# A change to a kernel

A Trainium2 kernel in raw Bass. Each change is traced through the code before it is run; then its result is given, and at the end why.

## The inputs

The reference program's inputs, by name, type and shape:

~~~text
x: float32 [8, 256, 128]
ctx_1024: float32 [8, 256, 128]
L0_attn_W_qkv: float32 [384, 128]
L0_attn_b_qkv: float32 [384]
L0_attn_W_out: float32 [128, 128]
L0_attn_b_out: float32 [128]
L0_xattn_Wq: float32 [128, 128]
L0_xattn_bq: float32 [128]
L0_xattn_Wk: float32 [128, 128]
L0_xattn_bk: float32 [128]
L0_xattn_Wv: float32 [128, 128]
L0_xattn_bv: float32 [128]
L0_ffn_scores: float32 [512, 8]
L0_ffn_expert_weights: float32 [512, 2]
L0_ffn_top_experts: int32 [512, 2]
L0_ffn_w1: float32 [128, 1024]
L0_ffn_w2: float32 [1024, 128]
L1_attn_W_qkv: float32 [384, 128]
L1_attn_b_qkv: float32 [384]
L1_xattn_Wq: float32 [128, 128]
L1_xattn_bq: float32 [128]
L1_xattn_Wk: float32 [128, 128]
L1_xattn_bk: float32 [128]
L1_xattn_Wv: float32 [128, 128]
L1_xattn_bv: float32 [128]
L1_xattn_Wo: float32 [128, 128]
L1_xattn_bo: float32 [128]
L1_ffn_routing_token: float32 [128]
L1_ffn_gamma_l: float32 [128]
L1_ffn_w1_l: float32 [64, 128]
L1_ffn_b1_l: float32 [64]
L1_ffn_w2_l: float32 [128, 64]
L1_ffn_b2_l: float32 [128]
L1_ffn_gamma_h: float32 [128]
L1_ffn_w1_h: float32 [512, 128]
L1_ffn_b1_h: float32 [512]
L1_ffn_w2_h: float32 [128, 512]
L1_ffn_b2_h: float32 [128]
~~~

## The kernel

This version passes the check below. Parts that the changes do not touch are left out, as marked.

~~~python
import concourse.bass as bass
from concourse import mybir
from contextlib import ExitStack
import numpy as np
fp32 = mybir.dt.float32
bf16 = mybir.dt.bfloat16
int32 = mybir.dt.int32
ALU = mybir.AluOpType
ACT = mybir.ActivationFunctionType
AX = mybir.AxisListType
B, S, D = 8, 256, 128
P = 128
NT = S // P
H, DH = 16, 8
HP = H // 2
# ... lines 16 to 21 left out
NG = H // G
EPS = 1e-5
L = 4
FT = 4
NF = 8
# ... lines 27 to 42 stand in the diff
def build(nc, t):
    ctx = ExitStack()
    with ctx:
        def sb(name, shape, dt=fp32):
            return ctx.enter_context(nc.sbuf_tensor(name + "_sb", shape, dt))
        def ps(name, shape, dt=fp32):
            return ctx.enter_context(nc.psum_tensor(name, shape, dt))
        def sem(name):
            return ctx.enter_context(nc.semaphore(name))
        x_all = sb("x_all", [P, B * NT, D])
        ctxT = sb("ctxT", [P, B * S])
        ident = sb("ident", [P, P])
        ident_bf = sb("ident_bf", [P, P], bf16)
        minus_half = sb("minus_half", [P, FT])
# ... lines 57 to 77 left out
        den_inv = sb("den_inv", [P, H, 2])
# ... lines 79 to 95 left out
        f_hT = probT[:, :, :, :].rearrange("p h t q -> p (h t q)").rearrange("p (f q) -> p f q", f=NF)
        f_w1 = sb("f_w1", [P, NF, P])
        f_w2 = sb("f_w2", [P, NF, D])
# ... lines 99 to 111 stand in the diff
        d_b1 = sb("d_b1", [P, NC])
# ... lines 113 to 123 stand in the diff
        s_row = row()
        shifted = row()
        e_row = row()
        k_inv = sb("k_inv", [B, S])
        min_junk = row()
# ... lines 129 to 133 left out
        at_one = row()
        n_at_one = sb("n_at_one", [B, 1])
        place = row()
# ... lines 137 to 144 stand in the diff
        s2_ps = [ps(f"s2_ps{i}", [P, NT, S]) for i in range(2)]
        pv_ps = [ps("pv_ps", [P, 2, S]), s1_ps[2]]
        prep_ps = ps("prep_ps", [P, 2, S])
        out_ps = ps("out_ps", [P, 512])
        prep_bf = prep_ps[:, :, :].bitcast(bf16)
        x_in = [sem(f"x_in{i}") for i in range(4)]
        w_in, w_cross_in, w_rest_in, b_rest_in = sem("w_in"), sem("w_cross_in"), sem("w_rest_in"), sem("b_rest_in")
        ctx_in = [sem(f"ctx_in{i}") for i in range(2)]
        kv_psum, kv_copied, v_ctx_ready = sem("kv_psum"), sem("kv_copied"), sem("v_ctx_ready")
        ones_ready, stack_clear = sem("ones_ready"), sem("stack_clear")
        filled = [sem(f"filled{i}") for i in range(3)]
        v_aug_ready, pool_const = sem("v_aug_ready"), sem("pool_const")
        stats_ready, mv_ready, rstd_step, rstd_ready, xn_ready = (
            sem("stats_ready"), sem("mv_ready"), sem("rstd_step"), sem("rstd_ready"), sem("xn_ready"))
        xnT_psum, xnT_ready, qk_psum, qk_ready = sem("xnT_psum"), sem("xnT_ready"), sem("qk_psum"), sem("qk_ready")
        part1_ready, rest_ready, parts_ready = sem("part1_ready"), sem("rest_ready"), sem("parts_ready")
        v_psum, v_ready = sem("v_psum"), sem("v_ready")
        bv_ready, fold_psum, bias_folded = sem("bv_ready"), sem("fold_psum"), sem("bias_folded")
        stacked, first_keys = [sem(f"stacked{i}") for i in range(3)], sem("first_keys")
        s1_psum, max_ready, maxT_psum, maxT_ready = sem("s1_psum"), sem("max_ready"), sem("maxT_psum"), sem("maxT_ready")
        max_in = [[sem(f"max_in{i}{hf}") for hf in range(2)] for i in range(3)]
        s2_psum, exp_ready, pv_psum, uT_ready = sem("s2_psum"), sem("exp_ready"), sem("pv_psum"), sem("uT_ready")
        u_psum, inv_ready, o_ready = sem("u_psum"), sem("inv_ready"), sem("o_ready")
        oT_psum, oT_ready, y_psum = sem("oT_psum"), sem("oT_ready"), sem("y_psum")
        biased, x_ready = sem("biased"), sem("x_ready")
        causal_step = sem("causal_step")
        sc_psum, mask_step, negmax1_ready, bias_ready, prob_ready = (
            sem("sc_psum"), sem("mask_step"), sem("negmax1_ready"), sem("bias_ready"), sem("prob_ready"))
        probT_psum, probT_ready, o1_psum, inv1_ready, x_mid = (
            sem("probT_psum"), sem("probT_ready"), sem("o1_psum"), sem("inv1_ready"), sem("x_mid"))
        f_in, f_stats_ready, f_mv_ready, f_rstd_ready, f_xn_ready = (
# ... lines 176 to 187 stand in the diff
            sem("weight_ready"), sem("w_psum"), sem("w_ready"), sem("x_final"))
        out_done = [sem(f"out_done{i}") for i in range(4)]
# ... lines 190 to 203 left out
        def v_count(n):
            return n + 1 if n < B else max(B, n + 1 - B)
# ... lines 206 to 208 left out
            return [n for n in (i + d, i + d + 1) if n - i == d + (n >= 3 * B) and in_middle(n)]
        FFN_STEP = B + 5
# ... lines 211 to 217 stand in the diff
            return n % B if n < 2 * B else (n + FT // NT) % B
        def tiles(n):
            return slice(NT * batch(n), NT * batch(n) + NT)
        def last_tiles(b):
            return tiles(3 * B + b)
# ... lines 223 to 229 left out
        def up_bank(c):
            return (s1_ps if c < NC else s2_ps)[c % 2][:, :, :].rearrange("p t q -> p (t q)")
        def heavy_bank(b):
            return s1_ps[b % 2][:, 0, :].rearrange("p (t d) -> p t d", d=D)
        def light_bank(b):
            return (prep_ps, out_ps2)[b % 2][:, 0, :].rearrange("p (t d) -> p t d", d=D)
        def split(eng, m):
# ... lines 237 to 244 left out
            eng.tensor_tensor(rest[:, :, :], qkf[:, u], parts[:, u, :, 0, :], ALU.subtract).then_inc(rest_ready, 1)
            eng.tensor_tensor(parts[:, u, :, 1, :], qkf[:, u], parts[:, u, :, 0, :], ALU.subtract).then_inc(rest_ready, 1)
            eng.wait_ge(rest_ready, 2 * n + 2)
            eng.tensor_tensor(parts[:, u, :, 2, :], rest[:, :, :], parts[:, u, :, 1, :], ALU.subtract).then_inc(parts_ready, 1)
            eng.wait_ge(parts_ready, n + 1)
        @block.sync
        def _(sp):
            def load_x(c):
                tiles = slice(4 * c, 4 * c + 4)
                sp.dma_start(x_all[:, tiles, :], t["x"].rearrange("b (t p) d -> p (b t) d", p=P)[:, tiles, :]).then_inc(x_in[c], 16)
# ... lines 255 to 301 left out
            for c in range(4):
                sp.wait_ge(x_final, 4 * c + 4)
                two = slice(last_tiles(2 * c).start, last_tiles(2 * c + 1).stop)
                sp.dma_start(t["out"].rearrange("b (t p) d -> p (b t) d", p=P)[:, two, :], x_all[:, two, :]).then_inc(out_done[c], 16)
# ... lines 306 to 308 left out
        def _(pool):
            pool.memset(ident[:, :], 0.0).then_inc(pool_const, 1)
            pool.memset(minus_half[:, :], -0.5).then_inc(pool_const, 1)
            pool.wait_ge(pool_const, 2)
            pool.affine_select(out=ident[:, :], in_=ident[:, :], compare_op=ALU.not_equal, fill=1.0, base=0,
                               pattern=[[-1, P]], channel_multiplier=1).then_inc(pool_const, 1)
            pool.wait_ge(pool_const, 3)
            pool.tensor_copy(ident_bf[:, :], ident[:, :]).then_inc(pool_const, 1)
            pool.memset(causal[:, :], 0.0).then_inc(causal_step, 1)
            pool.wait_ge(causal_step, 1)
            pool.affine_select(out=causal[:, :], in_=causal[:, :], compare_op=ALU.is_ge, fill=-1e30, base=0,
                               pattern=[[-1, P]], channel_multiplier=1).then_inc(causal_step, 1)
# ... lines 321 to 323 left out
            def rstd_step_(n):
# ... lines 325 to 328 left out
                pool.tensor_tensor(rstd[:, u, :], rstd[:, u, :], minus_half[:, 0:NT], ALU.pow).then_inc(rstd_ready, 1)
            def add_bias(m):
# ... lines 331 to 334 left out
                x2 = x_all[:, tiles(n), :]
                pool.tensor_tensor(x2, x2, b_vo[:, l, 1:2, :].broadcast_to([P, NT, D]), ALU.add).then_inc(biased, 1)
# ... lines 337 to 340 left out
            def v_ctx_bias(b):
                if b == 0:
# ... lines 343 to 367 stand in the diff
                pool.wait_ge(f_rstd_ready, 1)
# ... lines 369 to 374 stand in the diff
                            f_rstd_step()
                for n in range(lo, lo + B):
# ... lines 377 to 382 left out
                    elif 2 <= n < B or n >= B + AHEAD_C:
                        rstd_step_(item(n))
# ... lines 385 to 390 stand in the diff
                        v_ctx_bias(2 * (n - 3))
# ... lines 392 to 397 stand in the diff
                pool.tensor_tensor(h2, h2, d_b2[:, 0:1, :].broadcast_to([P, NT, D]), ALU.add).then_inc(heavy_ready, 1)
        @block.scalar
        def _(act):
            def exps(n, h):
                c = H * n + h
                act.wait_ge(s2_psum, c + 1)
                if c >= 8:
                    act.wait_ge(pv_psum, c // G - 1)
                act.activation(probT[:, c % 8], s2_ps[c % 2][:, :, :], ACT.Exp, scale=DH ** -0.5).then_inc(exp_ready, 1)
            def xnT_copy(n):
                bank = pv_ps[0] if in_middle(n) else prep_ps
                act.wait_ge(xnT_psum, n + 1)
                if n >= 2:
                    if (n - 2) // B == 1:
                        act.wait_ge(qk_psum, n - 1)
                    else:
                        act.wait_ge(v_psum, v_count(n - 2))
# ... lines 415 to 441 left out
            def u_copy(n):
                act.wait_ge(pv_psum, NG * n + NG)
                if n >= 2:
                    act.wait_ge(u_psum, n - 1)
                act.activation(uT[:, n % 2], pv_ps[0][:, :, :], ACT.Copy).then_inc(uT_ready, 1)
# ... lines 447 to 460 left out
            def xrT_copy(b):
                act.wait_ge(xrT_psum, b + 1)
                act.activation(xrT[:, S * b:S * b + S], prep_ps[:, 0, :], ACT.Copy).then_inc(xrT_ready, 1)
            def hidden(q, f):
                c = NC * q + f
                act.wait_ge(d_h_psum, c + 1)
                if q >= 2:
                    act.wait_ge(d_y_psum, 4 * (q - 1))
                act.activation(d_hT[:, q % 2, f, :], up_bank(c), ACT.Gelu, bias=d_b1[:, f:f + 1]).then_inc(d_h_ready, 1)
            def oT_copy(n):
                act.wait_ge(oT_psum, n + 1)
                if n >= 2:
                    act.wait_ge(y_psum, n - 1)
                act.activation(oT[:, n % 2, :], out_ps[:, 0:S], ACT.Copy).then_inc(oT_ready, 1)
# ... lines 475 to 505 left out
            for lo in MANY:
                if lo == B:
                    for i in range(B, 3 * B + 1):
# ... lines 509 to 520 left out
                        else:
                            if B <= i - 1 < 3 * B:
                                probT_copy(i - 1)
                            if i == B:
                                u_copy(B - 1)
# ... lines 526 to 528 left out
                                softmax_exps(i)
                            for n in ahead(i, 2):
# ... lines 531 to 549 stand in the diff
                            max_copy(i, 1)
                        if h == 4 and has(i, lo):
# ... lines 552 to 554 left out
                        for _ in range(KV_AT.get(i, ()).count(h)):
# ... lines 556 to 565 left out
                        if h == 11 and has(i - 1, lo):
                            oT_copy(i - 1)
                        if h == 15 and x is not None and has(i + 3, lo):
                            v_copy(i + 3)
                        if h == 0 and lo == B and has(i - 3, lo):
                            xrT_copy(i - 3 - B)
            def shift_exp(j):
                act.wait_ge(shifted_ready, j + 1)
                act.activation(e_row[:, :], shifted[:, :], ACT.Exp).then_inc(e_ready, 1)
            def branch_copies(q):
                for b in (2 * q, 2 * q + 1):
                    act.wait_ge(d_y_psum, 2 * b + 1)
# ... lines 578 to 594 stand in the diff
            dve.memset(one_rows[:, :], 1.0).then_inc(ones_ready, 1)
            def prepare_v_aug(slots, count):
# ... lines 597 to 600 left out
            def ln_stats(n):
# ... lines 602 to 604 left out
                if l == 1:
                    dve.wait_ge(x_ready, n - B + 1)
# ... lines 607 to 612 left out
                for k in range(NT):
                    dve.bn_stats(stats[:, u, k, :], x_all[:, tiles(n).start + k, :]).then_inc(stats_ready, 1)
# ... lines 615 to 627 left out
            def v_copy_ahead(m):
                n = item(m)
                dve.wait_ge(v_psum, v_count(n))
# ... lines 631 to 645 left out
            def normalise(n):
                u = n % 2
                dve.wait_ge(u_psum, n + 1)
                if n >= 2:
                    dve.wait_ge(oT_psum, n - 1)
                strips = out_ps[:, :].rearrange("p (j e) -> p j e", e=32)
                dve.reciprocal(den_inv[:, :, :], strips[:, :, DH:2 * UW:UW]).then_inc(inv_ready, 1)
                dve.wait_ge(inv_ready, n + 1)
                dve.tensor_tensor(o_tok[:, u].rearrange("p t (j s d) -> p (t j) s d", s=2, d=DH),
                                  strips[:, :, 0:2 * UW].rearrange("p j (s e) -> p j s e", e=UW)[:, :, :, 0:DH],
                                  den_inv[:, :, :].unsqueeze(3).broadcast_to([P, H, 2, DH]), ALU.mult).then_inc(o_ready, 1)
            def residual(n):
                dve.wait_ge(y_psum, n + 1)
                dve.wait_ge(biased, n + 1)
                x2 = x_all[:, tiles(item(n)), :]
                dve.tensor_tensor(x2, out_ps[:, 0:S].rearrange("p (t d) -> p t d", d=D), x2, ALU.add).then_inc(x_ready, 1)
# ... lines 662 to 669 left out
            def softmax_bias(n):
# ... lines 671 to 688 left out
                dve.tensor_scalar(negbias[:, r % 2, :], negbias_raw[:, r % 2, :], D ** -0.5, None,
                                  ALU.mult).then_inc(bias_ready, 1)
# ... lines 691 to 701 left out
            def f_norm_stats():
                dve.wait_ge(x_mid, FT // NT)
                for k in range(FT):
                    dve.bn_stats(f_stats[:, k, :], x_all[:, k, :]).then_inc(f_stats_ready, 1)
# ... lines 706 to 708 left out
            def f_apply():
                dve.wait_ge(f_rstd_ready, 2)
                for k in range(FT):
                    dve.tensor_scalar(f_xn[:, k, :], x_all[:, k, :], f_mv[:, k, 0:1], f_rstd[:, k:k + 1],
                                      ALU.subtract, ALU.mult).then_inc(f_xn_ready, 1)
                dve.wait_ge(f_in, 48)
                dve.tensor_tensor(f_wsum[:, :], f_ew[:, :, 0], f_ew[:, :, 1], ALU.add).then_inc(f_wsum_ready, 1)
            def f_residual(k):
# ... lines 717 to 719 left out
                dve.scalar_tensor_tensor(out=x_all[:, k, :], in0=out_ps[:, S:S + D], scalar=f_wsum[:, k:k + 1],
                                         in1=x_all[:, k, :], op0=ALU.mult, op1=ALU.add).then_inc(f_x, 1)
            def z_norm_stats(b):
                dve.wait_ge(x_ready, B + b + 1)
                for k in range(NT):
                    dve.bn_stats(z_stats[:, b % 2, k, :], x_all[:, last_tiles(b).start + k, :]).then_inc(z_stats_ready, 1)
# ... lines 726 to 753 stand in the diff
                dve.tensor_scalar(d_w1[:, NC - 1, :], d_w1[:, NC - 1, :], gamma[:, 1:2], D ** 0.5, ALU.mult, ALU.mult).then_inc(d_folded, 1)
                dve.memset(ones[:, :], 1.0).then_inc(s_row_ready, 1)
                dve.memset(k_inv[:, :], 1.0 / KEFF).then_inc(s_row_ready, 1)
                dve.memset(level[:, 0:1], S / KEFF * float(np.exp(LEVEL0))).then_inc(chain, 1)
            for lo in MANY:
                if lo == B:
                    fold_gamma()
                    for i in range(B, 3 * B + 1):
                        if i == B:
                            normalise(B - 1)
# ... lines 764 to 786 left out
                for i in steps_of(lo):
                    x = prepared(i, lo)
                    for h in range(H):
# ... lines 790 to 802 left out
                        if h == 4 and has(i - 1, lo):
                            normalise(i - 1)
# ... lines 805 to 811 left out
                        if h == 15 and has(i - 1, lo):
                            residual(i - 1)
                        if lo == B and has(i - 2, lo):
# ... lines 815 to 823 stand in the diff
            dve.tensor_reduce(shift[:, :], s_row[:, :], axis=AX.X, op=ALU.max).then_inc(s_row_ready, 1)
            dve.wait_ge(s_row_ready, 4)
            dve.tensor_scalar(shift[:, :], shift[:, :], 0.0, -LEVEL0, ALU.min, ALU.add).then_inc(s_row_ready, 1)
# ... lines 827 to 848 stand in the diff
                    dve.wait_ge(chain, steps + 2 * j + 1)
# ... lines 850 to 858 stand in the diff
                bits = level[:, a:a + 1].bitcast(int32)
                dve.wait_ge(chain, steps + 2 * j + 1)
                dve.tensor_scalar(exponent[:, :], bits, 23, None, ALU.logical_shift_right).then_inc(shift_step, 1)
                dve.tensor_scalar(bits, bits, 0x7FFFFF, 0x3F800000, ALU.bitwise_and, ALU.bitwise_or).then_inc(chain, 1)
                dve.wait_ge(shift_step, 3 * j + 1)
                dve.tensor_scalar(expo_f[:, :], exponent[:, :], LN2, -127 * LN2 - LEVEL0, ALU.mult, ALU.add).then_inc(shift_step, 1)
                dve.wait_ge(shift_step, 3 * j + 2)
                dve.tensor_tensor(shift[:, :], shift[:, :], expo_f[:, :], ALU.add).then_inc(shift_step, 1)
                dve.wait_ge(shift_step, 3 * j + 3)
# ... lines 868 to 876 stand in the diff
                                     op1=ALU.mult, accum_out=n_at_one[:, :]).then_inc(pick_step, 1)
            dve.reciprocal(inv_level[:, :], last_level).then_inc(score_step, 1)
            dve.wait_ge(pick_step, 2)
            dve.tensor_tensor_scan(out=place[:, :], data0=ones[:, :], data1=at_one[:, :], initial=0.0, op0=ALU.mult,
                                   op1=ALU.add).then_inc(pick_step, 1)
            dve.tensor_scalar(n_at_one[:, :], n_at_one[:, :], float(TOPK), None, ALU.is_le).then_inc(pick_step, 1)
            dve.wait_ge(score_step, 1)
            dve.tensor_scalar(score[:, :], e_row[:, :], inv_level[:, :], 1.0, ALU.mult, ALU.min).then_inc(score_step, 1)
            dve.wait_ge(pick_step, 4)
            dve.scalar_tensor_tensor(out=at_one[:, :], in0=place[:, :], scalar=float(TOPK), in1=at_one[:, :], op0=ALU.is_le,
                                     op1=ALU.mult).then_inc(pick_step, 1)
            dve.wait_ge(score_step, 2)
            dve.tensor_scalar(weight[:, :], score[:, :], -1.0, 1.0, ALU.mult, ALU.add).then_inc(score_step, 1)
            dve.wait_ge(pick_step, 5)
            dve.scalar_tensor_tensor(out=at_one[:, :], in0=highest[:, :], scalar=n_at_one[:, :], in1=at_one[:, :], op0=ALU.mult,
                                     op1=ALU.max).then_inc(pick_step, 1)
            dve.wait_ge(score_step, 3)
            dve.tensor_tensor(weight[:, :], weight[:, :], score[:, :], ALU.add).then_inc(score_step, 1)
            dve.wait_ge(pick_step, 6)
            dve.wait_ge(score_step, 4)
            dve.tensor_tensor(weight[:, :], at_one[:, :], weight[:, :], ALU.mult).then_inc(weight_ready, 1)
            dve.wait_ge(w_psum, 1)
            dve.tensor_copy(w_tok[:, :, :].rearrange("p t b -> p (t b)"), pv_ps[1][:, 0, 0:NT * B]).then_inc(w_ready, 1)
            dve.wait_ge(w_ready, 1)
            for b in range(B):
                for k in range(NT):
                    c = NT * b + k
                    if k == 0:
                        dve.wait_ge(heavy_ready, b + 1)
                        dve.wait_ge(light_done, b + 1)
                    x1 = x_all[:, last_tiles(b).start + k, :]
                    dve.scalar_tensor_tensor(out=x1, in0=heavy[:, c, :], scalar=w_tok[:, k, b:b + 1], in1=x1,
                                             op0=ALU.mult, op1=ALU.add).then_inc(x_final, 1)
        @block.tensor
        def _(pe):
# ... lines 912 to 943 left out
            def v_project(n):
                u, l = n % 2, n // B
                bank = pv_ps[1] if in_middle(n) else prep_ps
                for k in range(NT):
                    src = xnT[:, u, k * P:(k + 1) * P] if l in SELF else ctxT[:, S * batch(n) + k * P:S * batch(n) + (k + 1) * P]
# ... lines 949 to 993 left out
            def weighted_sum(n, g):
                pe.wait_ge(exp_ready, H * n + G * (g + 1))
                if g == 0:
                    pe.wait_ge(v_ready, v_count(item(n)))
                    if n >= 1:
                        pe.wait_ge(uT_ready, n)
                v_cols = v_aug[:, n % 4].rearrange("p t h e -> p t (h e)")
                for k in range(NT):
                    for q in range(G):
                        h, j = G * g + q, q ^ (g % 2)
                        first = 32 * h - UW * (q % 2)
                        i = pe.matmul(pv_ps[0][32 * j:32 * j + 32, g // 2, :], v_cols[:, k, first:first + 32], probT[:, h % 8, k, :],
                                      start=(g % 2 == 0 and k == 0), stop=(g % 2 == 1 and k == NT - 1))
                i.then_inc(pv_psum, 1)
            def u_transpose(n):
                pe.wait_ge(uT_ready, n + 1)
                if n >= 1:
                    pe.wait_ge(x_ready, n)
                for k in range(NT):
                    for hf in range(2):
                        c = (2 * k + hf) * P
                        i = pe.transpose(out_ps[:, c:c + P], uT[:, n % 2, hf, k * P:(k + 1) * P], ident[:, :])
                i.then_inc(u_psum, 1)
            def o_transpose(n):
                pe.wait_ge(o_ready, n + 1)
                for k in range(NT):
                    i = pe.transpose(out_ps[:, k * P:(k + 1) * P], o_tok[:, n % 2, k, :], ident[:, :])
                i.then_inc(oT_psum, 1)
            def xr_transpose(b):
                pe.wait_ge(xr_ready, b + 1)
                for k in range(NT):
                    i = pe.transpose(prep_ps[:, 0, k * P:(k + 1) * P], xr[:, b % 2, k, :], ident[:, :])
                i.then_inc(xrT_psum, 1)
            def out_project(n):
                pe.wait_ge(oT_ready, n + 1)
                for k in range(NT):
# ... lines 1030 to 1035 stand in the diff
                    if c >= 2:
                        pe.wait_ge(d_h_ready, c - 1)
                    pe.matmul(up_bank(c), d_w1[:, f, :], xrT[:, 2 * S * q:2 * S * (q + 1)],
                              start=True, stop=True).then_inc(d_h_psum, 1)
            def scores_one(n):
# ... lines 1041 to 1044 left out
                for k in range(NT):
                    w = P if n >= 2 * B and k == 0 else S
                    keys = k_ctx[:, S * batch(n):S * batch(n) + S] if n < 2 * B else qkf[:, u, 1, 0:w]
                    i = pe.matmul(s1_ps[r % 2][:, k, 0:w], qkf[:, u, 0, k * P:(k + 1) * P], keys, start=True, stop=True)
# ... lines 1049 to 1061 left out
            def weighted_sum_one(n):
# ... lines 1063 to 1066 left out
                else:
                    pe.wait_ge(v_ready, v_count(n))
# ... lines 1069 to 1100 left out
            for lo in MANY:
                if lo == B:
                    for i in range(B, 3 * B + 1):
# ... lines 1104 to 1129 left out
                        if i == B:
                            pe.wait_ge(exp_ready, H * B)
# ... lines 1132 to 1138 left out
                        for n in ahead(i, 1):
                            if n >= 2 * B:
                                pe.wait_ge(v_ready, v_count(n - 1))
# ... lines 1142 to 1146 left out
                        if i == B:
                            o_transpose(B - 1)
# ... lines 1149 to 1155 stand in the diff
                    x = prepared(i, lo)
                    if i == B:
                        pe.wait_ge(probT_ready, 2 * B)
                        pe.wait_ge(xnT_ready, 3 * B + AHEAD_C)
                        pe.wait_ge(v_ready, v_count(3 * B + AHEAD_C - 1))
                        pe.wait_ge(x_mid, 2 * B)
                    if x == B:
                        pe.wait_ge(w_rest_in, 16)
                    for h in range(H):
# ... lines 1165 to 1177 stand in the diff
                            if prep_free:
                                pe.wait_ge(*prep_free)
                            max_transpose(i, 1)
                            prep_free = (maxT_ready, 2 * i + 2)
                        if h == 3 and has(i - 1, lo):
                            u_transpose(i - 1)
# ... lines 1184 to 1188 left out
                        if h % G == 1 and h >= G and has(i, lo):
                            weighted_sum(i, h // G - 1)
# ... lines 1191 to 1199 left out
                        if h == 11 and has(i - 1, lo):
                            o_transpose(i - 1)
                        if h == 10 and has(i + 1, lo):
# ... lines 1203 to 1205 left out
                            prep_free = (maxT_ready, 2 * (i + 1) + 1)
                        for _ in range(KV_AT.get(i, ()).count(h)):
                            kv_project(kv_done)
                            kv_done += 1
                        if h == 14 and x is not None and x // B != 1:
# ... lines 1211 to 1213 left out
                            prep_free = (v_ready, v_count(x))
                        if h == 15 and has(i - 1, lo):
                            out_project(i - 1)
                        if h == 15 and lo == B and has(i - 2, lo) and i - 2 < lo + B - 1:
                            if prep_free:
# ... lines 1219 to 1237 stand in the diff
                    if b >= 2:
                        pe.wait_ge(light_done, b - 1)
                        pe.wait_ge(heavy_copied, b - 1)
                    toks = [slice((NT * e + k) * P, (NT * e + k + 1) * P) for k in range(NT)]
                    for k in range(NT):
                        for f in range(NC - 1):
# ... lines 1244 to 1269 stand in the diff
    perm = np.arange(D).reshape(HP, 2, DH).transpose(1, 2, 0).reshape(-1)
    o_order = np.array([[(4 * (2 * hf + ((j & 1) ^ s)) + (j ^ (j & 1) ^ s)) * DH + d for s in range(2) for d in range(DH)]
# ... lines 1272 to 1291 left out
    out["d_w1"] = np.concatenate([i["L1_ffn_w1_h"].T, pad(i["L1_ffn_w1_l"].T, 1)], 1).reshape(D, NC, P)
    out["d_w2"] = np.concatenate([i["L1_ffn_w2_h"].T, pad(i["L1_ffn_w2_l"].T, 0)], 0).reshape(NC, P, D).transpose(1, 0, 2)
# ... lines 1294 to 1308 left out
~~~

## The check

Each version is built for the chip and then run in the instruction-level simulator with its race detector on. The run must end, and the outputs must be finite and agree with the reference within bounds. A version can fail by a data race, a semaphore race, a deadlock, NaN or inf, wrong values, a read of memory that it has not written, or a refusal by the build. The simulator fills memory that was never written with NaN and refuses most reads of bytes that still belong to an earlier tile.

## Change 1, to the kernel above

~~~diff
--- before.py
+++ after.py
@@ -27,16 +27,15 @@
 NC = 5
 KEFF = 144.0
 TOPK = 128
-NEVER = -3e38
-TOP_HALVES_AHEAD = (3, 1)
+JUST_BELOW = -1e-37
+NEVER_ABOVE = 3e38
 BLOCKS = (25, 24)
 LEVEL0 = 62.0
-SHIFT_AT = (2, 4)
+RANKED = 5
 TOP = 80.0
 LN2 = float(np.log(2.0))
 KV_AT = {-2: (15, 15, 15), -1: (1, 4, 7, 10, 13)}
 FIRST = (0, 1, B)
-UP_AT = (2, 5, 8, 12, 14)
 AHEAD = 2
 AHEAD_C = 3
 SELF = (0, 2)
@@ -99,13 +98,17 @@
         f_ew = sb("f_ew", [P, FT, 2])
         f_wsum = sb("f_wsum", [P, FT])
         route = sb("route", [P, D])
+        s_raw = sb("s_raw", [P, B, NT])
         s_tok = sb("s_tok", [P, B, NT])
-        z = sb("z", [P, 2, NT, D])
+        rank_mask = sb("rank_mask", [P, NT, S])
+        rank_junk = sb("rank_junk", [P, S])
+        rank = sb("rank", [P, NT, B])
         z_stats = sb("z_stats", [P, 2, NT, 6])
         z_mv = sb("z_mv", [P, B, NT, 2])
         z_rstd = sb("z_rstd", [P, B, NT])
         s_junk = sb("s_junk", [P, D])
         rnorm = sb("rnorm", [P, B, NT])
+        xr_scale = sb("xr_scale", [P, B, NT])
         xr = sb("xr", [P, 2, NT, D])
         xrT = sb("xrT", [P, B * S])
         d_w1 = sb("d_w1", [P, NC, P])
@@ -113,11 +116,11 @@
         d_w2 = sb("d_w2", [P, NC, D])
         d_b2 = sb("d_b2", [P, 2, D])
         gamma = sb("gamma", [P, 2])
-        late = sb("late", [P, 8 * NC * P + 11 * S])
+        late = sb("late", [P, 8 * NC * P + 9 * S])
         stack_free = late[:, :]
         d_hT = stack_free[:, 0:8 * NC * P].rearrange("p (u f q) -> p u f q", u=2, f=NC)
         heavy = ctxT[:, :].rearrange("p (t d) -> p t d", d=D)
-        rows_free = iter(range(8 * NC * P, 8 * NC * P + 11 * S, S))
+        rows_free = iter(range(8 * NC * P, 8 * NC * P + 9 * S, S))
         def row():
             first = next(rows_free)
             return stack_free[0:B, first:first + S]
@@ -137,8 +140,6 @@
         highest = row()
         inv_level = sb("inv_level", [B, 1])
         score = row()
-        work = [row(), row()]
-        top8 = sb("top8", [B, 8])
         weight = row()
         w_tok = sb("w_tok", [P, NT, B])
         s1_ps = [ps(f"s1_ps{i}", [P, NT, S]) for i in range(3)]
@@ -176,12 +177,13 @@
             sem("f_in"), sem("f_stats_ready"), sem("f_mv_ready"), sem("f_rstd_ready"), sem("f_xn_ready"))
         f_xnT_psum, f_xnT_ready, f_h_psum, f_h_ready, f_y_psum, f_wsum_ready, f_x = (
             sem("f_xnT_psum"), sem("f_xnT_ready"), sem("f_h_psum"), sem("f_h_ready"), sem("f_y_psum"), sem("f_wsum_ready"), sem("f_x"))
-        d_in, d_folded, s_tok_ready, z_stats_ready, z_mv_ready, z_ready, rn_step, rn_ready = (
-            sem("d_in"), sem("d_folded"), sem("s_tok_ready"), sem("z_stats_ready"), sem("z_mv_ready"), sem("z_ready"), sem("rn_step"), sem("rn_ready"))
+        d_in, d_folded, s_tok_ready, z_stats_ready, z_mv_ready, s_raw_ready, rn_step, rn_ready = (
+            sem("d_in"), sem("d_folded"), sem("s_tok_ready"), sem("z_stats_ready"), sem("z_mv_ready"), sem("s_raw_ready"), sem("rn_step"), sem("rn_ready"))
+        mask_ready, others_psum, rank_ready, rank_psum = sem("mask_ready"), sem("others_psum"), sem("rank_ready"), sem("rank_psum")
         xr_ready, xrT_psum, xrT_ready, light_bias = sem("xr_ready"), sem("xrT_psum"), sem("xrT_ready"), sem("light_bias")
         d_h_psum, d_h_ready, d_y_psum, light_done, heavy_copied, heavy_ready = (
             sem("d_h_psum"), sem("d_h_ready"), sem("d_y_psum"), sem("light_done"), sem("heavy_copied"), sem("heavy_ready"))
-        shift_step, top_step, pick_step, score_step = sem("shift_step"), sem("top_step"), sem("pick_step"), sem("score_step")
+        shift_step, pick_step, score_step = sem("shift_step"), sem("pick_step"), sem("score_step")
         s_row_psum, s_row_ready, chain, shifted_ready, e_ready = (
             sem("s_row_psum"), sem("s_row_ready"), sem("chain"), sem("shifted_ready"), sem("e_ready"))
         weight_ready, w_psum, w_ready, x_final = (
@@ -211,7 +213,7 @@
         def at(lo, first, second):
             return second if lo else first
         def steps_of(lo):
-            return range(-3, B) if lo == 0 else range(B - 1, 2 * B + 2)
+            return range(-3, B) if lo == 0 else range(B - 1, 2 * B)
         def item(m):
             return m if m < B else m + 2 * B
         def batch(n):
@@ -343,25 +345,47 @@
                     pool.wait_ge(b_rest_in, 16)
                 pool.wait_ge(kv_copied, 2 * b + 2)
                 pool.tensor_tensor(v_ctx[:, b], v_ctx[:, b], b_vo[:, 1, 0:1, :].broadcast_to([P, NT, D]), ALU.add).then_inc(v_ctx_ready, 1)
+            def mask_of_ranks():
+                pool.memset(rank_mask[:, :, :], 0.0).then_inc(mask_ready, 1)
+                pool.wait_ge(mask_ready, 1)
+                for k in range(NT):
+                    pool.affine_select(out=rank_mask[:, k, :], in_=rank_mask[:, k, :], compare_op=ALU.is_ge, fill=JUST_BELOW,
+                                       base=-k * P, pattern=[[1, S]], channel_multiplier=-1).then_inc(mask_ready, 1)
+                    pool.wait_ge(mask_ready, 2 * k + 2)
+                    pool.affine_select(out=rank_mask[:, k, :], in_=rank_mask[:, k, :], compare_op=ALU.not_equal, fill=NEVER_ABOVE,
+                                       base=-k * P, pattern=[[1, S]], channel_multiplier=-1).then_inc(mask_ready, 1)
             def z_norms(b):
-                if b == 0:
-                    pool.wait_ge(d_in, 96)
                 pool.wait_ge(z_mv_ready, NT * (b + 1))
                 rs, rn, var = z_rstd[:, b, :], rnorm[:, b, :], z_mv[:, b, :, 1]
                 pool.tensor_scalar(rs, var, EPS, None, ALU.add).then_inc(rn_step, 1)
-                pool.wait_ge(rn_step, 5 * b + 1)
+                pool.wait_ge(rn_step, 6 * b + 1)
                 pool.tensor_tensor(rs, rs, minus_half[:, 0:NT], ALU.pow).then_inc(rn_step, 1)
-                pool.wait_ge(rn_step, 5 * b + 2)
+                pool.wait_ge(rn_step, 6 * b + 2)
+                pool.wait_ge(s_raw_ready, NT * (b + 1))
+                pool.tensor_tensor(s_tok[:, b, :], s_raw[:, b, :], rs, ALU.mult).then_inc(s_tok_ready, 1)
                 pool.tensor_tensor(rn, var, rs, ALU.mult).then_inc(rn_step, 1)
-                pool.wait_ge(rn_step, 5 * b + 3)
+                pool.wait_ge(rn_step, 6 * b + 3)
                 pool.tensor_tensor(rn, rn, rs, ALU.mult).then_inc(rn_step, 1)
-                pool.wait_ge(rn_step, 5 * b + 4)
+                pool.wait_ge(rn_step, 6 * b + 4)
                 pool.tensor_scalar(rn, rn, float(D), 1e-24, ALU.mult, ALU.max).then_inc(rn_step, 1)
-                pool.wait_ge(rn_step, 5 * b + 5)
-                pool.tensor_tensor(rn, rn, minus_half[:, 0:NT], ALU.pow).then_inc(rn_ready, 1)
-                pool.wait_ge(z_ready, b + 1)
+                pool.wait_ge(rn_step, 6 * b + 5)
+                pool.tensor_tensor(rn, rn, minus_half[:, 0:NT], ALU.pow).then_inc(rn_step, 1)
+                pool.wait_ge(rn_step, 6 * b + 6)
+                pool.tensor_tensor(xr_scale[:, b, :], rn, rs, ALU.mult).then_inc(rn_ready, 1)
+            def light_bias_(b):
+                if b == 0:
+                    pool.wait_ge(d_in, 96)
+                pool.wait_ge(xr_ready, b + 1)
                 x2 = x_all[:, last_tiles(b), :]
                 pool.tensor_tensor(x2, x2, d_b2[:, 1:2, :].broadcast_to([P, NT, D]), ALU.add).then_inc(light_bias, 1)
+            def xr_last():
+                b = B - 1
+                pool.wait_ge(rn_ready, B)
+                pool.wait_ge(xrT_psum, b - 1)
+                for k in range(NT):
+                    i = pool.tensor_scalar(xr[:, b % 2, k, :], x_all[:, last_tiles(b).start + k, :], z_mv[:, b, k, 0:1], xr_scale[:, b, k:k + 1],
+                                           ALU.subtract, ALU.mult)
+                i.then_inc(xr_ready, 1)
             def f_rstd_step():
                 pool.wait_ge(f_mv_ready, FT)
                 pool.tensor_scalar(f_rstd[:, :], f_mv[:, :, 1], EPS, None, ALU.add).then_inc(f_rstd_ready, 1)
@@ -369,6 +393,7 @@
                 pool.tensor_tensor(f_rstd[:, :], f_rstd[:, :], minus_half[:, :], ALU.pow).then_inc(f_rstd_ready, 1)
             for lo in MANY:
                 if lo == B:
+                    mask_of_ranks()
                     for n in range(B, 3 * B + AHEAD_C):
                         rstd_step_(n)
                         if n == B + 6:
@@ -385,6 +410,8 @@
                     add_bias(n)
                     if lo == B and n >= lo + 5:
                         z_norms(n - lo - 5)
+                    if lo == B and n >= lo + 6:
+                        light_bias_(n - lo - 6)
                     if n not in FIRST:
                         split(pool, n)
                     if lo == 0 and B // 2 > n - 3 >= 0:
@@ -392,6 +419,11 @@
                         v_ctx_bias(2 * (n - 3) + 1)
             for b in range(3, B):
                 z_norms(b)
+                if b < B - 1:
+                    light_bias_(b - 1)
+            xr_last()
+            light_bias_(B - 2)
+            light_bias_(B - 1)
             for b in range(B):
                 pool.wait_ge(heavy_copied, b + 1)
                 h2 = heavy[:, NT * b:NT * b + NT, :]
@@ -531,19 +563,12 @@
                                 xnT_copy(n)
                             if i == B:
                                 oT_copy(B - 1)
-                ups = 0
                 kv_done = 0 if lo == 0 else B
                 for i in steps_of(lo):
                     x = prepared(i, lo)
                     for h in range(H):
                         if has(i, lo):
                             exps(i, h)
-                        if i == 2 * B and h in UP_AT:
-                            if ups == 0:
-                                act.wait_ge(d_in, 96)
-                                act.wait_ge(s2_psum, 2 * H * B)
-                            hidden(0, ups)
-                            ups += 1
                         if h == 1 and has(i - 1, lo):
                             u_copy(i - 1)
                         if h == 3 and has(i, lo):
@@ -578,17 +603,26 @@
                     act.activation(heavy[:, NT * b:NT * b + NT, :], heavy_bank(b), ACT.Copy).then_inc(heavy_copied, 1)
                     act.wait_ge(d_y_psum, 2 * b + 2)
                     act.activation(x_all[:, last_tiles(b), :], light_bank(b), ACT.Copy).then_inc(light_done, 1)
-            for q in range(4):
-                for f in range(NC):
-                    if (q, f) == SHIFT_AT:
-                        shift_exp(1)
-                    if q >= 1:
-                        hidden(q, f)
-                if q == 0:
-                    xrT_copy(B - 1)
-                    shift_exp(0)
-                if q >= 1:
-                    branch_copies(q - 1)
+            def hiddens(q, chunks):
+                for f in chunks:
+                    hidden(q, f)
+            u_copy(2 * B - 1)
+            act.wait_ge(d_in, 96)
+            hiddens(0, (0, 1))
+            oT_copy(2 * B - 1)
+            xrT_copy(B - 3)
+            hiddens(0, (2, 3))
+            xrT_copy(B - 2)
+            hiddens(0, (4,))
+            hiddens(1, range(NC))
+            shift_exp(0)
+            branch_copies(0)
+            xrT_copy(B - 1)
+            hiddens(2, range(NC))
+            branch_copies(1)
+            shift_exp(1)
+            hiddens(3, range(NC))
+            branch_copies(2)
             branch_copies(3)
         @block.vector
         def _(dve):
@@ -726,28 +760,34 @@
                 for k in range(NT):
                     dve.wait_ge(z_stats_ready, NT * b + k + 1)
                     dve.bn_aggr(z_mv[:, b, k, :], z_stats[:, b % 2, k, :]).then_inc(z_mv_ready, 1)
-            def z_apply(b):
-                dve.wait_ge(rn_step, 5 * b + 2)
-                for k in range(NT):
-                    i = dve.tensor_scalar(z[:, b % 2, k, :], x_all[:, last_tiles(b).start + k, :], z_mv[:, b, k, 0:1], z_rstd[:, b, k:k + 1],
-                                          ALU.subtract, ALU.mult)
-                i.then_inc(z_ready, 1)
             def z_route(b):
                 if b == 0:
                     dve.wait_ge(d_in, 96)
-                dve.wait_ge(z_ready, b + 1)
+                dve.wait_ge(z_mv_ready, NT * (b + 1))
                 for k in range(NT):
                     c = NT * b + k
                     if c >= 1:
-                        dve.wait_ge(s_tok_ready, c)
-                    dve.scalar_tensor_tensor(out=s_junk[:, :], in0=z[:, b % 2, k, :], scalar=1.0, in1=route[:, :], op0=ALU.mult,
-                                             op1=ALU.mult, accum_out=s_tok[:, b, k:k + 1]).then_inc(s_tok_ready, 1)
+                        dve.wait_ge(s_raw_ready, c)
+                    dve.scalar_tensor_tensor(out=s_junk[:, :], in0=x_all[:, last_tiles(b).start + k, :], scalar=z_mv[:, b, k, 0:1], in1=route[:, :],
+                                             op0=ALU.subtract, op1=ALU.mult, accum_out=s_raw[:, b, k:k + 1]).then_inc(s_raw_ready, 1)
+            def xr_apply(b):
                 dve.wait_ge(rn_ready, b + 1)
                 if b >= 2:
                     dve.wait_ge(xrT_psum, b - 1)
                 for k in range(NT):
-                    i = dve.tensor_scalar(xr[:, b % 2, k, :], z[:, b % 2, k, :], rnorm[:, b, k:k + 1], None, ALU.mult)
+                    i = dve.tensor_scalar(xr[:, b % 2, k, :], x_all[:, last_tiles(b).start + k, :], z_mv[:, b, k, 0:1], xr_scale[:, b, k:k + 1],
+                                          ALU.subtract, ALU.mult)
                 i.then_inc(xr_ready, 1)
+            def ranks(b):
+                if b == 0:
+                    dve.wait_ge(mask_ready, 2 * NT + 1)
+                dve.wait_ge(others_psum, b + 1)
+                for k in range(NT):
+                    c = NT * b + k
+                    if c >= 1:
+                        dve.wait_ge(rank_ready, c)
+                    dve.scalar_tensor_tensor(out=rank_junk[:, :], in0=s1_ps[2][:, 0, :], scalar=s_tok[:, b, k:k + 1], in1=rank_mask[:, k, :],
+                                             op0=ALU.subtract, op1=ALU.is_gt, accum_out=rank[:, k, b:b + 1]).then_inc(rank_ready, 1)
             def fold_gamma():
                 dve.wait_ge(d_in, 96)
                 dve.tensor_scalar(d_w1[:, 0:NC - 1, :], d_w1[:, 0:NC - 1, :], gamma[:, 0:1], D ** 0.5, ALU.mult, ALU.mult).then_inc(d_folded, 1)
@@ -815,9 +855,20 @@
                             if h == 3:
                                 z_norm_stats(i - 2 - B)
                             if h == 7:
-                                z_apply(i - 2 - B)
-                            if h == 13:
                                 z_route(i - 2 - B)
+                            if h == 12:
+                                xr_apply(i - 2 - B)
+                        if i == 2 * B - 1 and h % 3 == 2:
+                            ranks(h // 3)
+            z_norm_stats(B - 2)
+            z_route(B - 2)
+            normalise(2 * B - 1)
+            ranks(RANKED)
+            xr_apply(B - 2)
+            residual(2 * B - 1)
+            z_norm_stats(B - 1)
+            z_route(B - 1)
+            ranks(B - 2)
             dve.wait_ge(s_row_psum, 1)
             dve.tensor_copy(s_row[:, :], pv_ps[0][0:B, 0, :]).then_inc(s_row_ready, 1)
             dve.wait_ge(s_row_ready, 3)
@@ -827,22 +878,10 @@
             dve.wait_ge(s_row_ready, 5)
             def reshift():
                 dve.tensor_scalar(shifted[:, :], s_row[:, :], shift[:, 0:1], TOP, ALU.subtract, ALU.min).then_inc(shifted_ready, 1)
-            def top_half(m):
-                r = m // 2
-                src = s_row[:, :] if r == 0 else work[(r - 1) % 2][:, :]
-                if m >= 1:
-                    dve.wait_ge(top_step, m)
-                if m % 2 == 0:
-                    dve.max(out=top8[:, :], in_=src).then_inc(top_step, 1)
-                else:
-                    dve.match_replace(out=work[r % 2][:, :], in_to_replace=top8[:, :], in_values=src,
-                                      imm_value=NEVER).then_inc(top_step, 1)
             reshift()
-            steps, halves = 0, 0
+            ranks(B - 1)
+            steps = 0
             for j, count in enumerate(BLOCKS):
-                for _ in range(TOP_HALVES_AHEAD[j]):
-                    top_half(halves)
-                    halves += 1
                 dve.wait_ge(e_ready, j + 1)
                 for k in range(count):
                     a = steps % 2
@@ -850,9 +889,6 @@
                     dve.scalar_tensor_tensor(out=min_junk[:, :], in0=e_row[:, :], scalar=level[:, a:a + 1], in1=k_inv[:, :],
                                              op0=ALU.min, op1=ALU.mult, accum_out=level[:, 1 - a:2 - a]).then_inc(chain, 1)
                     steps += 1
-                    if halves < 2 * (TOPK // 8) - sum(TOP_HALVES_AHEAD[j + 1:]):
-                        top_half(halves)
-                        halves += 1
                 a = steps % 2
                 if j == len(BLOCKS) - 1:
                     break
@@ -868,9 +904,8 @@
                 reshift()
                 dve.wait_ge(chain, steps + 2 * j + 2)
                 dve.tensor_scalar(level[:, a:a + 1], level[:, a:a + 1], float(np.exp(LEVEL0)), None, ALU.mult).then_inc(chain, 1)
-            dve.wait_ge(top_step, 2 * (TOPK // 8))
-            dve.tensor_scalar(highest[:, :], work[(TOPK // 8 - 1) % 2][:, :], NEVER, None, ALU.is_equal).then_inc(pick_step, 1)
-            assert halves == 2 * (TOPK // 8)
+            dve.wait_ge(rank_psum, 1)
+            dve.tensor_scalar(highest[:, :], s1_ps[2][0:B, 1, :], TOPK - 0.5, None, ALU.is_lt).then_inc(pick_step, 1)
             dve.wait_ge(chain, steps + 2 * (len(BLOCKS) - 1) + 1)
             last_level = level[:, steps % 2:steps % 2 + 1]
             dve.scalar_tensor_tensor(out=at_one[:, :], in0=e_row[:, :], scalar=last_level, in1=ones[:, :], op0=ALU.is_ge,
@@ -1030,6 +1065,20 @@
                     i = pe.matmul(out_ps[:, k * D:(k + 1) * D], oT[:, n % 2, k * P:(k + 1) * P], w_att[:, item(n) // B, 3, :],
                                   start=True, stop=True)
                 i.then_inc(y_psum, 1)
+            def spread_scores(b):
+                pe.wait_ge(s_tok_ready, b + 1)
+                if b == 0:
+                    pe.wait_ge(max_ready, 2 * H * B)
+                if b >= 1:
+                    pe.wait_ge(rank_ready, NT * b)
+                for k in range(NT):
+                    i = pe.transpose(s1_ps[2][:, 0, k * P:(k + 1) * P], s_tok[:, b, k:k + 1].broadcast_to([P, P]), ident[:, :])
+                i.then_inc(others_psum, 1)
+            def rank_transpose():
+                pe.wait_ge(rank_ready, NT * B)
+                for k in range(NT):
+                    i = pe.transpose(s1_ps[2][0:B, 1, k * P:(k + 1) * P], rank[:, k, :], ident[:, :])
+                i.then_inc(rank_psum, 1)
             def up(q, chunks=range(NC)):
                 for f in chunks:
                     c = NC * q + f
@@ -1149,7 +1198,6 @@
                             out_project(B - 1)
                     pe.wait_ge(prob_ready, NT * 2 * B)
                     pe.wait_ge(v_ready, v_count(3 * B + AHEAD_C - 1))
-                ups = 0
                 prep_free = (qk_ready, 2 * (3 * B + AHEAD_C)) if lo else None
                 kv_done = 0 if lo == 0 else B
                 for i in steps_of(lo):
@@ -1165,13 +1213,8 @@
                         if (i, h) == (0, 0):
                             pe.wait_ge(kv_copied, 2 * B)
                         both_scores(i, h, has(i, lo), has(i + 1, lo))
-                        if i == 2 * B and h in UP_AT:
-                            if ups == 0:
-                                pe.wait_ge(d_folded, 2)
-                                pe.wait_ge(xrT_ready, 2)
-                                pe.wait_ge(max_ready, 2 * H * B)
-                            up(0, [ups])
-                            ups += 1
+                        if i == 2 * B - 1 and h % 3 == 2:
+                            spread_scores(h // 3)
                         if h == 1 and has(i - 1, lo):
                             weighted_sum(i - 1, 3)
                         if h == 3 and has(i, lo):
@@ -1219,19 +1262,12 @@
                                 pe.wait_ge(*prep_free)
                             xr_transpose(i - 2 - B)
                             prep_free = (xrT_ready, i - 2 - B + 1)
-            pe.wait_ge(x_ready, 2 * B)
-            pe.wait_ge(v_ready, v_count(4 * B - 1))
-            pe.wait_ge(maxT_ready, 4 * B)
-            pe.wait_ge(max_ready, 2 * H * B)
-            pe.wait_ge(exp_ready, 2 * H * B)
-            pe.wait_ge(uT_ready, 2 * B)
             def weight_transpose():
                 pe.wait_ge(weight_ready, 1)
                 for k in range(NT):
                     i = pe.transpose(pv_ps[1][:, 0, k * B:(k + 1) * B], weight[:, k * P:(k + 1) * P], ident[0:B, 0:B])
                 i.then_inc(w_psum, 1)
             def down(q):
-                pe.wait_ge(xrT_ready, B)
                 for e in range(2):
                     b = 2 * q + e
                     pe.wait_ge(d_h_ready, NC * (q + 1))
@@ -1244,26 +1280,52 @@
                             i = pe.matmul(heavy_bank(b)[:, k, :], d_hT[:, q % 2, f, toks[k]], d_w2[:, f, :],
                                           start=(f == 0), stop=(f == NC - 2))
                     i.then_inc(d_y_psum, 1)
-                    if b == B - 1:
-                        weight_transpose()
                     pe.wait_ge(light_bias, b + 1)
                     for k in range(NT):
                         pe.matmul(light_bank(b)[:, k, :], ident[:, :], x_all[:, last_tiles(b).start + k, :], start=True, stop=False)
                         i = pe.matmul(light_bank(b)[:, k, :], d_hT[:, q % 2, NC - 1, toks[k]], d_w2[:, NC - 1, :],
                                       start=False, stop=True)
                     i.then_inc(d_y_psum, 1)
-            pe.wait_ge(s_tok_ready, NT * B)
-            for k in range(NT):
-                i = pe.transpose(pv_ps[0][0:B, 0, k * P:(k + 1) * P], s_tok[:, :, k], ident[:, :])
-            i.then_inc(s_row_psum, 1)
+            def s_rows():
+                pe.wait_ge(s_tok_ready, B)
+                pe.wait_ge(uT_ready, 2 * B)
+                for k in range(NT):
+                    i = pe.transpose(pv_ps[0][0:B, 0, k * P:(k + 1) * P], s_tok[:, :, k], ident[:, :])
+                i.then_inc(s_row_psum, 1)
+            pe.wait_ge(d_folded, 2)
+            pe.wait_ge(xrT_ready, 2)
+            up(0, (0, 1))
+            weighted_sum(2 * B - 1, 3)
+            spread_scores(RANKED)
+            u_transpose(2 * B - 1)
+            o_transpose(2 * B - 1)
+            pe.wait_ge(maxT_ready, 4 * B)
+            xr_transpose(B - 3)
+            up(0, (2, 3))
+            out_project(2 * B - 1)
+            spread_scores(B - 2)
+            pe.wait_ge(xrT_ready, B - 2)
+            xr_transpose(B - 2)
+            up(0, (4,))
+            pe.wait_ge(xrT_ready, 4)
+            pe.wait_ge(exp_ready, 2 * H * B)
+            up(1, (0, 1, 2))
+            s_rows()
+            spread_scores(B - 1)
+            up(1, (3, 4))
             pe.wait_ge(xrT_ready, B - 1)
+            pe.wait_ge(x_ready, 2 * B)
+            down(0)
+            rank_transpose()
+            pe.wait_ge(light_done, 1)
             xr_transpose(B - 1)
-            for q in range(5):
-                if 1 <= q < 4:
-                    pe.wait_ge(xrT_ready, 2 * q + 2)
-                    up(q)
-                if q >= 1:
-                    down(q - 1)
+            up(2)
+            down(1)
+            pe.wait_ge(xrT_ready, B)
+            up(3)
+            down(2)
+            down(3)
+            weight_transpose()
 def laid_out(i):
     def pad(a, axis):
         return np.concatenate([a, np.zeros(a.shape[:axis] + (P - a.shape[axis],) + a.shape[axis + 1:], a.dtype)], axis)
~~~

### Trace

1. The hunks in order:
   - Constants: `NEVER`, `TOP_HALVES_AHEAD`, `SHIFT_AT` and `UP_AT` go. `JUST_BELOW`, `NEVER_ABOVE` and `RANKED = 5` come.
   - SBUF: `z` goes. `s_raw`, `rank_mask`, `rank_junk`, `rank` and `xr_scale` come. `late` loses two rows, with `work` and `top8`.
   - Semaphores: `z_ready` and `top_step` go. `s_raw_ready`, `mask_ready`, `others_psum`, `rank_ready` and `rank_psum` come.
   - `steps_of(B)` shrinks from `range(7, 18)` to `range(7, 16)`.
   - Pool: `mask_of_ranks`, six-step `z_norms`, separate `light_bias_`, and `xr_last`.
   - Scalar: in-loop `hidden` goes; the tail is written out flat, with `xrT_copy(B - 3)`, `(B - 2)` and `(B - 1)`.
   - Vector: `z_route` reads `x_all`; `xr_apply` and `ranks` are added; a flat tail; the top-8 extraction goes.
   - Tensor: `spread_scores`, `rank_transpose`, `s_rows`, a flat tail, `weight_transpose` last.

2. Rows and mask. `row()` hands out 9 rows instead of 11, and the two `work` rows are gone, so the iterator balances. `mask_ready` gets 1 + 2·2 = 5 increments, and `ranks(0)` waits for `2 * NT + 1` = 5. In `mask_of_ranks` the second select of k waits for 2k + 2: 2, then 4, each covering the first select of its own k. This closes.

3. Pool counts. `z_norms(b)` raises `rn_step` six times: add, pow, two mults, tensor_scalar, pow. The waits 6b + 1 to 6b + 6 match. `s_tok_ready` rises once per batch, and `spread_scores(b)` waits for b + 1. `light_bias_` runs for batches 0 and 1 at n = 14 and 15, then 2 to 5 in the b loop, then 6 and 7: eight in order. `light_bias_(0)` waits for `xr_ready` 1, from Vector step i = 10, h = 12, which needs only `z_norms(0)`, issued at n = 13. No cycle appears.

4. Can the Pool increment of `xr_ready` overtake Vector's seventh? `xr_last` follows `z_norms(7)`, which waits for `s_raw_ready` 16. Vector issues `z_route(B - 1)` after `xr_apply(B - 2)`, and the Trainium skill gives the Vector queue as strict FIFO. So seven increments precede the eighth. This closes.

5. `ranks` operands. in0 is `s1_ps[2][:, 0, :]` in PSUM, in1 and the scalar are in SBUF, so at most one tensor comes from PSUM. `spread_scores(0)` waits for `max_ready` 2·H·B, after the last reader of first-pass scores. Later spreads wait for `rank_ready` 2b, covering both reads of the previous batch. Calls on both engines run 0 to 4 in step 15 (h = 2, 5, 8, 11, 14), then 5, 6 and 7. `rank_transpose` waits for 16, so no rank read overlaps it. `weight_transpose` shares this bank through `pv_ps[1]`, but `weight_ready` follows the read that makes `highest`. This closes.

6. Vector's batch steps under the shorter loop. With has(i - 2) in the second pass, i = 10 to 15 gives z_norm_stats, z_route and xr_apply for batches 0 to 5. The tail does 6, then 7, with `xr_last` covering the final xr. Each batch occurs once.

7. Scalar's `xrT_copy`. In the loop `if h == 0 and lo == B and has(i - 3, lo)` gives i = 11 to 15, so batches 0 to 4. The tail does 5, 6 and 7. Each batch occurs once.

8. Does Tensor's `xr_transpose` match? The unchanged condition is `if h == 15 and lo == B and has(i - 2, lo) and i - 2 < lo + B - 1:`. At i = 10 it gives batch 0. At i = 13 it gives batch 3. At the last step, i = 15, i - 2 = 13 is below 15, so it issues `xr_transpose(5)`. The definition of `has` is left out, but Vector needs the same `has(13, 8)` to be true for batch 5's `z_route` and `xr_apply` at i = 15; otherwise nobody handles that batch. So the loop covers batches 0 to 5. The new tail then issues `xr_transpose(B - 3)`, which is `xr_transpose(5)` again.

9. Values. The in-loop transpose waits for `xr_ready` 6, which Vector supplies at i = 15, h = 12. It writes `prep_ps[:, 0, :]` and takes `xrT_psum` to 6. The tail call meets the same `xr_ready` 6 at once, writes the same PSUM bytes and takes `xrT_psum` to 7. Between them Tensor waits on `d_folded`, `xrT_ready` 2, `exp_ready`, `s_tok_ready`, `rank_ready`, the u and o chain and `maxT_ready` 4·B. None of these is `xrT_ready` 6.

10. Could Scalar's copy of batch 5 be finished anyway? `xrT_copy(B - 3)` comes after `oT_copy(2 * B - 1)`, which waits for `oT_psum` 16 from `o_transpose(15)`. Tensor issues the second transpose directly after that one, with only `maxT_ready` between. Scalar reads `prep_ps[:, 0, :]` as soon as `xrT_psum` is at least 6, already true. So the read and the second write both become free after `o_transpose(15)`, with nothing ordering them. They use one bank and all quadrants; the Trainium skill says a TensorE write with a ScalarE read there at the same time is a collision.

11. The offset continues. `xrT_copy(B - 2)` waits for `xrT_psum` 7, which the duplicate already supplied. Tensor's true `xr_transpose(6)` waits for `xrT_ready` 6 and then writes `prep_ps` while Scalar may be copying it into batch 6's columns. `xrT_copy(7)` can likewise pass at 8, one transpose early. Without race detection, stale rows would reach `xrT` and give wrong values.

12. Is anything met earlier? `up(0, (0, 1))` needs `xrT_ready` 2 and score banks 0 and 1, free by `max_ready`. The added `xr_transpose(5)` in the loop needs `z_norms(5)`, whose inputs come from Vector at i = 15, h = 3 and 7; no wait there depends on Tensor beyond h = 14. A hang before the tail is not indicated. The broadcast transposes of `s_tok` use a zero free step and a 128-partition SBUF operand, and the partition dimension is untouched; the Trainium skill names no rule against that.

13. Forecast. The counts of ranks, norms and biases close. The fault is the second `xr_transpose(5)`, whose PSUM write is unordered with Scalar's copy from `prep_ps`; the wrong columns in `xrT` come after it. The race should be reported first, with wrong values as the result if it were not. The remaining doubt is the omitted `has`, which Vector's steps nearly fix.

Verdict before the run: it fails with a data race (chance of passing: 5 in 100).

### Result

The version failed with a data race.

~~~text
PsumBankConflict: PSUM bank conflict (core 0): Activation READ(prep_ps) and the earlier PE WRITE(prep_ps) both use PSUM bank 6, partitions 0-31, and nothing orders them: the earlier instruction is PE instruction #2136 and engine Activation is only synchronized with PE instructions through #2134.
Prior Instruction I-7243 :  PE Matmult out=[dt.float32@prep_ps_set+128:[[512, 128], [1, 128]]] in=[dt.float32@ident_sb_set:[[128, 128], [1, 128]], dt.float32@xr_sb_set+384:[[512, 128], [1, 128]]] start_tensor_calc=True stop_tensor_calc=True is_transpose=True tile_size=(128, 128) tile_position=(0, 0)  update:S[xrT_psum]++1
Current Instruction I-2272 : ACT Activation wait:S[xrT_psum]>=6 out=[dt.float32@xrT_sb_set+1280:[[2048, 128], [1, 256]]] in=[dt.float32@prep_ps_set:[[512, 128], [1, 256]], 0, 1, 0] func=ActivationFunctionType.Copy  update:S[xrT_ready]++1
~~~

## Trying a fix

Steps 8 to 10 found it: `xr_sb_set+384` and `xrT_sb_set+1280` belong to batch 5, and PE #2136 is the tail's repeated write, while `xrT_psum>=6` counts the loop's. The tail's order pairs with `xrT_copy(B - 3)`, so the loop must stop at batch 4.

~~~diff
--- before.py
+++ after.py
@@ -1258,5 +1258,5 @@
                         if h == 15 and has(i - 1, lo):
                             out_project(i - 1)
-                        if h == 15 and lo == B and has(i - 2, lo) and i - 2 < lo + B - 1:
+                        if h == 15 and lo == B and has(i - 2, lo) and i - 2 < lo + B - 3:
                             if prep_free:
                                 pe.wait_ge(*prep_free)
~~~

Tensor now transposes batches 0 to 4 in the loop and 5, 6, 7 in the tail, so `xrT_psum` 6, 7 and 8 each belong to their own copy. `xr_apply(B - 2)` needs count 5 and `xr_last` count 6, both supplied without a cycle. `maxT_ready` 4·B should free `prep_ps` before batch 5. The risk is a later fault in the tail that the conflict hid; the printed waits show none. Chance of passing: 86 in 100.

The patched version passed the check.

The run confirms that issuing batch 5 once ends the conflict in the simulator; the patched version was not run on a chip. The patch cures the fault and gives up the earlier issue of batch 5's transpose at step 15. "the loop must stop at batch 4" is false: dropping the tail's `xr_transpose(B - 3)` would also leave one call. That `maxT_ready` frees `prep_ps` rests partly on left-out lines.

## Why change 1 failed

The rule, from the message and the PSUM page, is that two engines must be ordered on a bank and quadrant, whichever bytes of it they touch. Before change 1 the loop ran to i = 17 and supplied batches 0 to 6; the tail added only batch 7, behind `pe.wait_ge(xrT_ready, B - 1)`. A chip is exposed too: the page gives wrong reads for such an overlap.

The trace in hindsight. The forecast was right, by the true cause.

Step 12 is false in "The added `xr_transpose(5)` in the loop": that condition is unchanged and gave batch 5 at i = 15 before as well; the added call is the one in the tail.

Step 8 leaned on the left-out `has`. The message supports it, since the read's count was already reached when the duplicate wrote. Step 5's claim about the last reader of the first-pass scores rests partly on left-out lines. The patched version settles, for the simulator, the doubts about ranks, broadcast transposes and a hang. Step 11's early copies are absent there, as the count is restored.

To carry over. When a pipelined loop is shortened and its last steps are written out flat, list for each engine which batches the remaining loop still issues and which the tail issues. A duplicated producer must be ordered with the reader, before its read or after it, and it shifts every later count of its semaphore by its own increment, here one.
